# A change to a kernel

A Trainium2 kernel in raw Bass. Each change is traced through the code before it is run; then its result is given, and at the end why.

## The inputs

From the reference program:

~~~python
kernel_name = 'mk_xattn_seq_d2_seqx_r4_f3f353'
~~~

The reference program's inputs, by name, type and shape:

~~~text
x: float32 [8, 100, 512]
ctx_2048: float32 [8, 361, 512]
L0_xattn_w_q: float32 [512, 512]
L0_xattn_w_k: float32 [512, 512]
L0_xattn_w_v: float32 [512, 512]
L0_xattn_w_o: float32 [512, 512]
L0_xattn_alpha: float32 []
L1_xattn_ln1_scale: float32 [512]
L1_xattn_ln1_offset: float32 [512]
L1_xattn_wq1: float32 [512, 2048]
L1_xattn_bq1: float32 [2048]
L1_xattn_wk1: float32 [512, 2048]
L1_xattn_bk1: float32 [2048]
L1_xattn_wv1: float32 [512, 2048]
L1_xattn_bv1: float32 [2048]
L1_xattn_wo1: float32 [2048, 512]
L1_xattn_bo1: float32 [512]
L1_xattn_bias_k1: float32 [1, 1, 16, 128]
L1_xattn_bias_v1: float32 [1, 1, 16, 128]
L1_xattn_ln2_scale: float32 [512]
L1_xattn_ln2_offset: float32 [512]
L1_xattn_wq2: float32 [512, 2048]
L1_xattn_bq2: float32 [2048]
L1_xattn_wk2: float32 [512, 2048]
L1_xattn_bk2: float32 [2048]
L1_xattn_wv2: float32 [512, 2048]
L1_xattn_bv2: float32 [2048]
L1_xattn_wo2: float32 [2048, 512]
L1_xattn_bo2: float32 [512]
L1_xattn_bias_k2: float32 [1, 1, 16, 128]
L1_xattn_bias_v2: float32 [1, 1, 16, 128]
L1_xattn_ln_mlp_scale: float32 [512]
L1_xattn_ln_mlp_offset: float32 [512]
L1_xattn_w_fc1: float32 [512, 2048]
L1_xattn_b_fc1: float32 [2048]
L1_xattn_w_fc2: float32 [2048, 512]
L1_xattn_b_fc2: float32 [512]
~~~

## The kernel

This version passes the check below. Parts that the changes do not touch are left out, as marked.

~~~python
from contextlib import ExitStack
import numpy as np
import concourse.bass as bass
from concourse import mybir
F32 = mybir.dt.float32
F32R = mybir.dt.float32r
ACT = mybir.ActivationFunctionType
ALU = mybir.AluOpType
AX_X = mybir.AxisListType.X
P = 128
B, L, D = 8, 100, 512
S = 361
T = S + 1
H = 16
DC = D // P
HALVES = 2
TURNS = HALVES
NB = B // HALVES
N = NB * L
NQ = N // 2
CH = 121
CHUNKS = [(0, CH), (CH, CH), (2 * CH, T - 2 * CH)]
LAYERS = 2
FB = 16
EPS = 1e-5
HEAD_SCALE = float(P) ** -0.5
FULL_SCALE = float(D) ** -0.5
BQ, BK, BV, BIAS_K, BIAS_V = range(5)
SCALE_COL, OFFSET_COL, RES_COL = range(3)
BLK = 125
SLOTS = 5
RING = SLOTS * L
BLOCKS = [(j * BLK, min(BLK, H * L - j * BLK)) for j in range(-(-H * L // BLK))]
UNITS = [(0, 1), (2, 3), (4, 5), (6, 7), (8, 9), (10, 11, 12)]
WIDE = 350
PT_STEP = BLK + 1
# ... lines 37 to 42 stand in the diff
    (1, 1, "a"): "v0", (1, 1, "b"): "v1", (1, 2, "a"): "q5 o0", (1, 2, "b"): "q6 k5", (1, 3, "a"): "o1 k6",
    (2, 0, "b"): "q7 v2 v3 o2 k7 v4", (2, 1, "a"): "o3", (2, 1, "m"): "q8", (2, 1, "b"): "o4",
    (2, 2, "a"): "k8", (2, 2, "b"): "q9", (2, 3, "a"): "k9",
# ... lines 46 to 56 stand in the diff
ORDER = [piece for place in PLACES for piece in pieces(place)]
W_AT = {piece: i for i, piece in enumerate(ORDER)}
OUTPUTS = {"q": 1, "k": DC, "v": 1, "o": DC}
R_AT = {piece: sum(OUTPUTS[kind] for kind, _ in ORDER[:i]) for i, piece in enumerate(ORDER)}
R_LAYER = sum(OUTPUTS[kind] for kind, _ in ORDER)
W_LAYER = len(ORDER)
WBUFS = 4
# ... lines 64 to 77 stand in the diff
T_AT = {at: i for i, at in enumerate(TURNED)}
S_AT = {at: i for i, at in enumerate(SCORED)}
S_LAYER = len(S_AT)
PARTS = [2 if len(unit) == 2 else DC for unit in UNITS]
U_AT = {(k, b): sum(PARTS[kk] for kk, _ in STEPS[:i]) for i, (k, b) in enumerate(STEPS)}
U_LAYER = sum(PARTS[k] for k, _ in STEPS)
def made_in_order():
    def products(place):
        return [("y", R_AT[piece] + m) for piece in pieces(place) for m in range(OUTPUTS[piece[0]])]
    def attended(k, b):
        return [("u", U_AT[k, b] + part) for part in range(PARTS[k])]
    order, before = products("start"), []
# ... lines 90 to 96 stand in the diff
def made_before_turn(k, b, x):
    done = len(pieces("start"))
    for kk, bb in STEPS:
        after = {"a": len(pieces((kk, bb, "a"))), "m": len(pieces((kk, bb, "m"))), "b": len(pieces((kk, bb, "b")))}
        if (kk, bb) == (k, b) and x == 0:
            return done + after["a"] + after["m"]
        if (kk, bb) == (k, b) and x < len(UNITS[k]) - 1:
            return done + sum(after.values())
        done += sum(after.values())
        if (kk, bb) == (k, b):
# ... lines 107 to 114 stand in the diff
    p0_d = nc.dram_tensor("p0_scratch", (HALVES * LAYERS, NB, H * L), F32).ap()
    with ExitStack() as ctx:
        def sb(name, shape, dt=F32, stack=ctx):
            return stack.enter_context(nc.sbuf_tensor(name, shape, dt))
        def split(name, shape, stack=ctx):
            return sb(name + "_hi", shape, F32R, stack), sb(name + "_lo", shape, F32R, stack)
        def sem(name):
            return ctx.enter_context(nc.semaphore(name))
        ident = sb("ident", [P, P])
        mean_w = sb("mean_w", [P, P])
# ... lines 125 to 135 left out
        w0_hi, w0_lo = split("w0", [P, DC, LAYERS * H])
        s0_cols = sb("s0_cols", [P, len(BLOCKS), NB])
# ... lines 138 to 152 left out
        with ExitStack() as single:
# ... lines 154 to 167 left out
            vo_hi, vo_lo = split("w_vo", [P, DC, D], single)
# ... lines 169 to 174 left out
        with ExitStack() as mlp:
            x_next = sb("x_next", [P, DC, N], F32, mlp)
            sb("before_norm_too", [P, DC * (RING - N)], F32, mlp)
            sb("norm_space", [P, 2 * 9 * NQ], F32, mlp)
            sb("before_g", [P, 2 * N], F32, mlp)
            g_hi, g_lo = split("g", [P, 2, N], mlp)
            mlp_stage2 = sb("mlp_stage2", [P, 2, D], F32, mlp)
            sb("before_w1", [P, NB * RING - 2 * D], F32, mlp)
            w1_hi, w1_lo = split("w1", [P, 2, D], mlp)
            w2_hi, w2_lo = split("w2", [P, 2, D], mlp)
            mlp_stage3 = sb("mlp_stage3", [P, 2, D], F32, mlp)
            sb("before_stages", [P, 3 * NB * RING - 10 * D], F32, mlp)
            mlp_stage = [sb(f"mlp_stage{j}", [P, 2, D], F32, mlp) for j in range(2)] + [mlp_stage2, mlp_stage3]
        a_hi, a_lo = split("a", [P, DC, NB, RING])
        with ExitStack() as layer_start:
            s0_rows = sb("s0_rows", [H, N], F32, layer_start)
# ... lines 191 to 197 stand in the diff
        aside_hi, aside_lo = split("aside", [P, N])
        with ExitStack() as before_layers:
            key_stage = sb("key_stage", [P, KEYS, D], F32, before_layers)
        w_hi, w_lo = zip(*[split(f"wbuf{j}", [P, D]) for j in range(WBUFS)])
        stage = [sb(f"stage{j}", [P, D]) for j in range(STAGES)]
        w0 = sb("w0", [P, DC, LAYERS * H])
        psum = ctx.enter_context(nc.psum_tensor("psum", [P, 8, 512], F32))
        bank = [psum[:, j, :] for j in range(8)]
        S_BANK, PT_BANK, M_BANK = 0, 2, 3
        def sems(names):
            return [sem(n) for n in names.split()]
        const_ready, const0 = sems("const_ready const0")
        alpha_ld, cols_ld, mlp_b_ld = sems("alpha_ld cols_ld mlp_b_ld")
# ... lines 211 to 215 left out
        x_hi_s, x_lo_s, ct_hi_s, ct_lo_s, cr_hi_s, cr_lo_s = sems("x_hi_s x_lo_s ct_hi_s ct_lo_s cr_hi_s cr_lo_s")
        lw_mm, lw_hi, lw_lo, lq_mm, lq_hi, lq_lo, lr_mm, lr_hi, lr_done = sems(
            "lw_mm lw_hi lw_lo lq_mm lq_hi lq_lo lr_mm lr_hi lr_done")
        ls_mm, ls_max, ls_neg, ls_exp, ls_rcp = sems("ls_mm ls_max ls_neg ls_exp ls_rcp")
        lp_mm, lp_hi, lp_lo, lu_mm, lu_copied, lt_mm, lu_hi, lu_lo = sems("lp_mm lp_hi lp_lo lu_mm lu_copied lt_mm lu_hi lu_lo")
        rows_ld, diff_s, diff_out, kw_s, kw_sum, w0_hi_s, w0_s, kdot_s, kdot_done, b0_mm, b0_s = sems(
            "rows_ld diff_s diff_out kw_s kw_sum w0_hi_s w0_s kdot_s kdot_done b0_mm b0_s")
        kb_ld = [sem(f"kb_ld{j}") for j in range(KEYS)]
        late_ld = sem("late_ld")
        norm_ld, n_mean, n_cen, n_sq, n_var, n_sd, n_rstd, n_scaled, n_hi, n_lo = sems(
            "norm_ld n_mean n_cen n_sq n_var n_sd n_rstd n_scaled n_hi n_lo")
# ... lines 227 to 233 stand in the diff
        s_mm, s_col, s_max, s_exp, s_rcp, s_norm = sems("s_mm s_col s_max s_exp s_rcp s_norm")
        pt_mm, pt_hi, pt_lo, u_mm, u_hi, u_lo = sems("pt_mm pt_hi pt_lo u_mm u_hi u_lo")
        mstage_ld = [sem(f"mstage_ld{j}") for j in range(4)]
        w1_hi_s, w2_hi_s, w1_ready, w2_ready = sems("w1_hi_s w2_hi_s w1_ready w2_ready")
        g_mm, g_gelu, g_hi_s, g_lo_s, m_mm, m_add = sems("g_mm g_gelu g_hi_s g_lo_s m_mm m_add")
        landed = sem("landed")
        def wait(eng, s, count):
            if count > 0:
                eng.wait_ge(s, count)
        def chunk(ap, c):
            return ap[:, c * P:(c + 1) * P]
        def attended(turn):
            return ((h_hi, h_lo), (x1_hi, x1_lo))[turn]
# ... lines 247 to 250 left out
        def p0_written(s):
            return 16 * (s // 2 + 1)
        def slot(h):
            return slice(h % SLOTS * L, (h % SLOTS + 1) * L)
        def columns(ap):
            return ap.rearrange("p (b q) -> p b q", q=L)
        def made_queries(h):
# ... lines 258 to 263 stand in the diff
            f0, f1 = BLOCKS[UNITS[k][0]][0], sum(BLOCKS[UNITS[k][-1]])
            turn = min(f1, (f0 // RING + 1) * RING)
            return [(0, turn - f0, ring(f0, turn - f0))] + [(turn - f0, f1 - f0, ring(turn, f1 - turn))] * (f1 > turn)
        def pt_columns(k, x):
            f0, rows = BLOCKS[UNITS[k][x]]
            start = f0 - BLOCKS[UNITS[k][0]][0]
            return slice(start, start + rows)
        def later_out(j, turn, m):
            n = (0, DC, 2 * DC)[j + turn] + m
            return n, bank[1 + n % 3][:, 0:N]
# ... lines 274 to 276 left out
        def mean_of(j, n):
            return bank[5 + n if j == BETWEEN else n][:, 0:NQ]
        def var_of(j, n):
            return bank[5 + n][:, NQ:N] if j == BETWEEN else bank[2 + n][:, 0:NQ]
        def made_bank(kind, n):
            return bank[M_BANK + (M_AT[kind, n] + 2) % MBUFS]
# ... lines 283 to 290 left out
        def _(sp):
# ... lines 292 to 296 left out
            def load_stage(use, src):
                sp.dma_start(stage[use % STAGES][:, :], src).then_inc(stage_ld[use % STAGES], 16)
            def load_key_weights(i):
                wait(sp, kw_s, i - KEYS + 1)
                sp.dma_start(kb[i % KEYS][:, :], diff_d[i].partition_broadcast(P)).then_inc(kb_ld[i % KEYS], 16)
                sp.dma_start(key_stage[:, i % KEYS, :], head_w_d[i * 4 + KINDS.index("q")]).then_inc(kb_ld[i % KEYS], 16)
            def load_late_key_weights(i):
                sp.wait_ge(kw_sum, i)
                sp.dma_start(kb_late[:, :], diff_d[i].partition_broadcast(P)).then_inc(late_ld, 16)
                sp.dma_start(key_stage_late[:, :], head_w_d[i * 4 + KINDS.index("q")]).then_inc(late_ld, 16)
            def load_weights(ph, i):
                kind, h = ORDER[i]
                wait(sp, stage_free, ph * W_LAYER + i - STAGES + 1)
# ... lines 310 to 342 left out
            for i in range(2):
                load_weights(0, i)
            some_key_weights(KEYS_BEFORE - 9)
# ... lines 346 to 353 stand in the diff
                  .then_inc(p0_ld[g % P0_BUFS], 16)
            for half in range(HALVES):
                for l in range(LAYERS):
                    ph = half * LAYERS + l
                    early = WBUFS + STAGES
# ... lines 359 to 362 left out
                    wait(sp, s_col, ph * S_LAYER)
                    sp.dma_start(s0_d.rearrange("(h n) -> h n", n=N), s0_rows[:, :]).then_inc(s0_out, 16)
                    sp.wait_ge(s0_out, ph * 16 + 16)
                    whole = len(BLOCKS) - 1
                    rows0 = s0_d[0:whole * BLK * NB].rearrange("(j p b) -> p j b", p=BLK, b=NB)
                    rows1 = s0_d[whole * BLK * NB:H * N].rearrange("(p b) -> p b", b=NB)
                    sp.dma_start(s0_cols[0:112, 0:whole, :], rows0[0:112]).then_inc(s0_ld, 16)
# ... lines 370 to 383 stand in the diff
                        for i in range(early):
                            load_weights(ph + 1, i)
                for fb in range(FB):
                    if fb == 0:
                        sp.wait_ge(u_mm, (ph + 1) * U_LAYER)
                    elif fb == 2:
                        sp.wait_ge(y_mm, (ph + 1) * R_LAYER)
# ... lines 391 to 405 left out
        def _(pool):
# ... lines 407 to 418 left out
            def key_diff():
# ... lines 420 to 422 left out
                nc.gpsimd.tensor_tensor(dv_cols[:, :], cols[:, BIAS_V, :], cols[:, BV, :], ALU.subtract).then_inc(dv_s, 1)
# ... lines 424 to 426 left out
            def key_weights(i):
# ... lines 428 to 430 left out
                wait(pool, kw_sum, i - len(kw) + 1)
                nc.gpsimd.tensor_tensor(kw[i % len(kw)][:, :, :], key_stage[:, i % KEYS, :].rearrange("p (c k) -> p c k", k=P),
                                        kb[i % KEYS][:, :].unsqueeze(1).broadcast_to((P, DC, P)), ALU.mult).then_inc(kw_s, 1)
            def split_weights(ph, i):
                use = ph * W_LAYER + i
                held = stage[use % STAGES][:, :]
                hi, lo = w_hi[i % WBUFS][:, :], w_lo[i % WBUFS][:, :]
                pool.wait_ge(stage_ld[use % STAGES], use // STAGES * 16 + 16)
                if i >= WBUFS:
                    user = ORDER[i - WBUFS]
                    pool.wait_ge(y_mm, ph * R_LAYER + R_AT[user] + OUTPUTS[user[0]])
                elif ph > 0:
                    user = ORDER[W_LAYER - WBUFS + i]
                    pool.wait_ge(y_mm, (ph - 1) * R_LAYER + R_AT[user] + OUTPUTS[user[0]])
                copy(hi, held).then_inc(w_hi_s, 1)
                pool.wait_ge(w_hi_s, ph * W_LAYER + i + 1)
                nc.gpsimd.tensor_tensor(lo, held, hi.bitcast(F32), ALU.subtract).then_inc(stage_free, 1)
# ... lines 448 to 467 left out
            for half in range(HALVES):
# ... lines 469 to 476 left out
                pool.wait_ge(y_mm, ph * R_LAYER + R_AT["v", H - 1] + 1)
# ... lines 478 to 497 left out
        def _(pe):
            def mm3(out, a_h, a_l, x_hi, x_lo, start=True, stop=True):
                pe.matmul(out, a_h, x_hi, start=start, stop=False)
                pe.matmul(out, a_h, x_lo, start=False, stop=False)
                return pe.matmul(out, a_l, x_hi, start=False, stop=stop)
# ... lines 503 to 521 left out
            def single_head():
# ... lines 523 to 535 left out
                def queries1(m):
                    n, out = later_out(0, 0, m)
                    pe.wait_ge(x_lo_s, 2)
                    wait(pe, lr_done, n - 2)
                    product(out, lambda c: chunk(qk_hi[:, c, :], m), lambda c: chunk(qk_lo[:, c, :], m),
                            lambda c: x1_hi[:, c, :], lambda c: x1_lo[:, c, :]).then_inc(lr_mm, 1)
                def some_outputs(turn, m, b0, b1):
                    n, out = later_out(1, turn, m)
                    u_hi, u_lo = attended(turn)
                    pe.wait_ge(lu_lo, turn * NB + b1)
# ... lines 546 to 553 left out
                def scores0(g):
                    turn, b = divmod(g, NB)
# ... lines 556 to 558 left out
                    wait(pe, ls_exp, g - 1)
# ... lines 560 to 564 left out
                def turn_probs0(g):
# ... lines 566 to 568 left out
                    wait(pe, lp_lo, g)
# ... lines 570 to 572 left out
                def attend0(g):
# ... lines 574 to 578 left out
                    wait(pe, lu_copied, g)
# ... lines 580 to 583 left out
                def turned(g):
                    pe.wait_ge(lu_copied, g + 1)
                    wait(pe, lu_lo, g)
# ... lines 587 to 625 left out
                turned(4)
                attend0(5)
                scores0(7)
                turned(5)
# ... lines 630 to 633 left out
                turned(6)
# ... lines 635 to 637 left out
                turned(7)
# ... lines 639 to 644 left out
            def mean_sums(j, x, added):
                for c in range(DC):
                    added(c)
                    for n in range(2):
# ... lines 649 to 657 stand in the diff
                else:
                    keep_busy(BUSY_AT_CENTRE)
                for n in range(2):
                    for c in range(DC):
                        pe.wait_ge(n_sq, n_chunks(j, n, c))
                        mm = pe.matmul(var_of(j, n), mean_w[:, :], sq[:, n, c, :], start=(c == 0), stop=(c == DC - 1))
                    mm.then_inc(n_var, 1)
            def layer(half, l):
                ph = half * LAYERS + l
                j = norm_at(half, l)
                if j != BETWEEN:
# ... lines 669 to 673 left out
                    keep_busy(BUSY_AT_ROOTS)
                def free_bank(kind, n):
                    at = M_AT[kind, n] - MBUFS
                    if at >= 0:
                        user, before = MADE[at]
                        if user == "y":
                            pe.wait_ge(y_done, ph * R_LAYER + before + 1)
                        else:
                            pe.wait_ge(u_lo, ph * U_LAYER + before + 1)
                    return made_bank(kind, n)
                def output(kind, h, m=0):
                    return free_bank("y", R_AT[kind, h] + m)[:, 0:N]
# ... lines 686 to 697 left out
                def first_queries(h, n):
                    hi, lo = weights("q", h)
                    done = product_of_norm(output("q", h)[:, piece(n)], lambda c: chunk(hi, c), lambda c: chunk(lo, c), j, n)
                    if n == 1:
                        done.then_inc(y_mm, 1)
                def queries(h):
                    hi, lo = weights("q", h)
                    product(output("q", h), lambda c: chunk(hi, c), lambda c: chunk(lo, c),
                            lambda c: h_hi[:, c, :], lambda c: h_lo[:, c, :]).then_inc(y_mm, 1)
                def through_keys(h):
                    hi, lo = weights("k", h)
                    pe.wait_ge(y_done, ph * R_LAYER + R_AT["q", h] + 1)
                    q_hi, q_lo = made_queries(h)
                    for m in range(DC):
                        mm3(output("k", h, m), chunk(hi, m), chunk(lo, m), q_hi, q_lo).then_inc(y_mm, 1)
                def values(h):
                    k = UNIT_OF[h]
                    last = ph * U_LAYER + U_AT[k, NB - 1]
                    hi, lo = weights("v", h)
                    out = output("v", h)
                    for c in range(DC):
                        if c % (DC // PARTS[k]) == 0:
                            pe.wait_ge(u_lo, last + c * PARTS[k] // DC + 1)
                        mm = mm3(out, chunk(hi, c), chunk(lo, c), a_hi[:, c, :, slot(h)], a_lo[:, c, :, slot(h)],
                                 start=(c == 0), stop=(c == DC - 1))
                    mm.then_inc(y_mm, 1)
# ... lines 724 to 732 stand in the diff
                def scores(k, b, x):
                    i = S_AT[k, b, x]
                    f0, rows = BLOCKS[UNITS[k][x]]
                    last_head = (f0 + rows - 1) // L
                    pe.wait_ge(y_done, ph * R_LAYER + R_AT["k", last_head] + DC)
                    wait(pe, s_exp, ph * S_LAYER + i - 1)
                    ctx_b = slice(b * T, (b + 1) * T)
                    product(bank[S_BANK + i % 2][0:rows, 0:T], lambda c: a_hi[:, c, b, ring(f0, rows)],
                            lambda c: a_lo[:, c, b, ring(f0, rows)], lambda c: c_hi[:, c, ctx_b],
                            lambda c: c_lo[:, c, ctx_b]).then_inc(s_mm, 1)
                def turn_probs(k, b, x):
                    i = S_AT[k, b, x]
                    rows = BLOCKS[UNITS[k][x]][1]
                    pe.wait_ge(s_norm, ph * S_LAYER + i + 1)
                    turn = ph * S_LAYER + T_AT[k, b, x]
# ... lines 748 to 753 stand in the diff
                    mm.then_inc(pt_mm, 1)
                def attend(k, b):
                    wide = BLOCKS[UNITS[k][-1]][0] + BLOCKS[UNITS[k][-1]][1] - BLOCKS[UNITS[k][0]][0]
                    pe.wait_ge(pt_lo, ph * S_LAYER + T_AT[k, b, len(UNITS[k]) - 1] + 1)
                    per = DC // PARTS[k]
                    for m in range(DC):
# ... lines 760 to 763 left out
                        for t, (_, rows) in enumerate(CHUNKS):
                            mm = mm3(out, chunk(r_hi[0:rows, 3 * b + t, :], m), chunk(r_lo[0:rows, 3 * b + t, :], m),
# ... lines 766 to 774 left out
                run_pieces("start", 2)
                pe.wait_ge(ct_lo_s, (TURNS + 2 * half) * NB)
                pe.wait_ge(cr_lo_s, (TURNS + half) * NB)
                before = None
                for k, b in STEPS:
                    last = None if before is None else (*before, len(UNITS[before[0]]) - 1)
# ... lines 781 to 788 left out
                    elif k in LATE and b == 1:
                        run_pieces((k, b, "a"))
                        scores(k, b, 1)
                        turn_probs(*last)
                        run_pieces((k, b, "m"))
                        attend(*before)
                        turn_probs(k, b, 0)
                        run_pieces((k, b, "b"))
                    else:
                        scores(k, b, 0)
                        if before is not None:
                            turn_probs(*last)
                        run_pieces((k, b, "a"))
                        scores(k, b, 1)
                        if before is not None:
                            attend(*before)
                        turn_probs(k, b, 0)
                        run_pieces((k, b, "b"))
                        if len(UNITS[k]) == 3 and b == 0:
                            turn_probs(k, b, 1)
                            scores(k, b, 2)
                        elif len(UNITS[k]) == 3:
                            scores(k, b, 2)
                            turn_probs(k, b, 1)
# ... lines 813 to 819 stand in the diff
                ph = half * LAYERS + LAYERS - 1
                j = norm_at(half, LAYERS)
                again = half + 1 < HALVES
# ... lines 823 to 827 left out
                else:
                    keep_busy(BUSY_AT_ROOTS)
                def first_hidden(fb, n):
                    pe.wait_ge(w1_ready, half * FB + fb + 1)
                    done = product_of_norm(bank[fb % 2][:, piece(n)], lambda c: chunk(w1_hi[:, fb % 2, :], c),
                                           lambda c: chunk(w1_lo[:, fb % 2, :], c), j, n)
                    if n == 1:
                        done.then_inc(g_mm, 1)
                def hidden(fb):
                    pe.wait_ge(w1_ready, half * FB + fb + 1)
                    pe.wait_ge(g_lo_s, half * FB + fb - 1)
                    product(bank[fb % 2][:, 0:N], lambda c: chunk(w1_hi[:, fb % 2, :], c),
                            lambda c: chunk(w1_lo[:, fb % 2, :], c), lambda c: h_hi[:, c, :], lambda c: h_lo[:, c, :])\
# ... lines 841 to 862 left out
        def _(act):
# ... lines 864 to 873 left out
            def single_head():
# ... lines 875 to 878 left out
                def weights_hi(j):
                    for g in range(j * DC, j * DC + DC):
                        act.wait_ge(lw_mm, g + 1)
                        copy((qk_hi, vo_hi)[j][:, g % DC, :], bank[g]).then_inc(lw_hi, 1)
                def queries0_hi(m):
                    act.wait_ge(lq_mm, m + 1)
                    copy(q2_hi[:, m, :], bank[m][:, 0:N]).then_inc(lq_hi, 1)
# ... lines 886 to 889 left out
                def exp0(g):
                    act.wait_ge(ls_neg, g + 1)
                    wait(act, lp_mm, g - 1)
# ... lines 893 to 895 left out
                def probs0_hi(g):
                    act.wait_ge(lp_mm, g + 1)
                    wait(act, lu_mm, g - 1)
                    copy(p0_hi[0:CH, g % 2, :, :].rearrange("p t q -> p (t q)"), bank[6][0:CH, 0:3 * L]).then_inc(lp_hi, 1)
                def rows_of(g):
                    act.wait_ge(lu_mm, g + 1)
                    act.wait_ge(ls_rcp, g + 1)
                    wait(act, lt_mm, g - 1)
# ... lines 904 to 980 left out
            def norm_roots(j):
                for n in range(2):
                    act.wait_ge(n_var, n_pieces(j, n))
                    nc.scalar.activation(var_of(j, n), var_of(j, n), ACT.Sqrt, bias=eps_col[:, :]).then_inc(n_sd, 1)
            def norm_hi(j):
                for n in range(2):
                    for c in range(DC):
                        act.wait_ge(n_scaled, n_chunks(j, n, c))
                        nc.scalar.activation(h_hi[:, c, piece(n)], cen[:, n, c, :], ACT.Identity,
                                             bias=norm_p[:, j % (LAYERS + 1), c, OFFSET_COL:OFFSET_COL + 1]).then_inc(n_hi, 1)
            def layer(half, l):
# ... lines 992 to 1003 left out
                def bias_row():
                    act.wait_ge(s0_mm, ph * 2 + 2)
                    act.wait_ge(b0_s, 1)
                    nc.scalar.activation(s0_rows[:, :].rearrange("h (q b) -> h b q", b=NB),
                                         bank[PT_BANK][0:H, 0:N].rearrange("h (b q) -> h b q", q=L), ACT.Identity,
                                         bias=s0_bias[:, l:l + 1], scale=HEAD_SCALE).then_inc(s0_row, 1)
                def made(kind, h, m=0):
                    n = R_AT[kind, h] + m
                    act.wait_ge(y_mm, ph * R_LAYER + n + 1)
                    return columns(made_bank("y", n)[:, 0:N])
                def bias_of(kind, h):
                    return cols[:, kind, l * H + h:l * H + h + 1]
                def queries_hi(h):
                    if ph == 0 and h == ASIDE[0]:
                        act.wait_ge(kw_sum, LAYERS * H)
                    nc.scalar.activation(made_queries(h)[0], made("q", h), ACT.Identity, bias=bias_of(BQ, h))\
                        .then_inc(y_hi, 1)
                def through_keys_hi(h):
                    for m in range(DC):
# ... lines 1023 to 1030 stand in the diff
                        if kind != "o":
                            {"q": queries_hi, "k": through_keys_hi, "v": values_hi}[kind](h)
                def exps(k, b, x):
                    i = S_AT[k, b, x]
                    rows = BLOCKS[UNITS[k][x]][1]
                    act.wait_ge(s_max, ph * S_LAYER + i + 1)
                    if i >= 2:
# ... lines 1038 to 1046 stand in the diff
                def probs_hi(k, b, x):
                    i = T_AT[k, b, x]
                    rows = BLOCKS[UNITS[k][x]][1]
                    act.wait_ge(pt_mm, ph * S_LAYER + i + 1)
# ... lines 1051 to 1059 stand in the diff
                        act.wait_ge(u_mm, ph * U_LAYER + U_AT[k, b] + part + 1)
                        wide = ring_parts(k)[-1][1]
                        held = made_bank("u", U_AT[k, b] + part)[:, 0:per * wide].rearrange("p (m q) -> p m q", q=wide)
                        for c0, c1, to in ring_parts(k):
                            kept = copy(a_hi[:, part * per:(part + 1) * per, b, to], held[:, :, c0:c1])
# ... lines 1065 to 1068 left out
                wait(act, landed, half * (DC * 16) + 16)
                run_pieces("start", 2)
                before = None
                for k, b in STEPS:
                    last = None if before is None else (*before, len(UNITS[before[0]]) - 1)
# ... lines 1074 to 1108 stand in the diff
                def w1_high(k):
                    act.wait_ge(mstage_ld[k % 4], half * (FB // 4 * 16) + k // 4 * 16 + 16)
                    if k >= 2:
# ... lines 1112 to 1128 left out
                for fb in range(FB):
# ... lines 1130 to 1135 left out
                    copy(g_hi[:, fb % 2, :], bank[fb % 2][:, 0:N]).then_inc(g_hi_s, 1)
# ... lines 1137 to 1160 left out
        def _(dve):
# ... lines 1162 to 1164 left out
            def low_biased(out, value, bias, hi):
                return nc.vector.scalar_tensor_tensor(out=out, in0=value, scalar=bias, in1=hi.bitcast(F32), op0=ALU.add,
                                                      op1=sub)
# ... lines 1168 to 1194 left out
            def single_head():
                def weights_lo(j):
                    for g in range(j * DC, j * DC + DC):
                        dve.wait_ge(lw_hi, g + 1)
                        low((qk_lo, vo_lo)[j][:, g % DC, :], bank[g], (qk_hi, vo_hi)[j][:, g % DC, :]).then_inc(lw_lo, 1)
                def queries0_lo(m):
                    dve.wait_ge(lq_hi, m + 1)
                    low(q2_lo[:, m, :], bank[m][:, 0:N], q2_hi[:, m, :]).then_inc(lq_lo, 1)
# ... lines 1203 to 1206 left out
                def maxima0(g):
                    st = stats[0:L, g % 2, :]
                    dve.wait_ge(ls_mm, g + 1)
                    nc.vector.reduce_max(st[:, 0:1], bank[4 + g % 2][0:L, 1:T], AX_X).then_inc(ls_max, 1)
                    dve.wait_ge(ls_max, g + 1)
                    nc.vector.tensor_scalar(st[:, 1:2], st[:, 0:1], -FULL_SCALE, None, ALU.mult).then_inc(ls_neg, 1)
                def reciprocal0(g):
                    st = stats[0:L, g % 2, :]
                    dve.wait_ge(ls_exp, g + 1)
                    wait(dve, lu_copied, g - 1)
# ... lines 1217 to 1334 left out
            def add(out, value, x, l, m, first):
                if first:
                    bias = norm_p[:, l, m, RES_COL:RES_COL + 1]
                    return nc.vector.scalar_tensor_tensor(out=out, in0=value, scalar=bias, in1=x, op0=ALU.add, op1=ALU.add)
                return nc.vector.tensor_tensor(out, value, x, ALU.add)
            def layer(half, l):
# ... lines 1341 to 1343 left out
                def made(kind, h, m=0):
                    n = R_AT[kind, h] + m
                    return columns(made_bank("y", n)[:, 0:N])
                def hi_made(kind, h, m=0):
                    at = W_AT[kind, h]
                    dve.wait_ge(y_hi, ph * (R_LAYER - H * DC) + sum(OUTPUTS[x] for x, _ in ORDER[:at] if x != "o") + m + 1)
                def bias_of(kind, h):
                    return cols[:, kind, l * H + h:l * H + h + 1]
                def queries_lo(h):
                    hi_made("q", h)
                    q_hi, q_lo = made_queries(h)
                    low_biased(q_lo, made("q", h), bias_of(BQ, h), q_hi).then_inc(y_done, 1)
                def through_keys_lo(h):
                    for m in range(DC):
                        hi_made("k", h, m)
# ... lines 1359 to 1365 stand in the diff
                    nc.vector.scalar_tensor_tensor(out=made("v", h), in0=p0_b[:, g % P0_BUFS, :, :],
# ... lines 1367 to 1373 stand in the diff
                        n = ph * R_LAYER + R_AT["o", h] + m
                        if ORDER[W_AT["o", h] - 1][0] == "o":
                            dve.wait_ge(y_done, n - DC + 1)
                        dve.wait_ge(y_mm, n + 1)
                        add(columns(xT[:, m, :]), made("o", h, m), columns(xT[:, m, :]), l, m, h == 0).then_inc(y_done, 1)
                def run_pieces(place):
                    for kind, h in pieces(place):
                        {"q": queries_lo, "k": through_keys_lo, "v": values_lo, "o": add_output}[kind](h)
                def maxima(k, b, x):
                    j = UNITS[k][x]
                    i = S_AT[k, b, x]
                    rows = BLOCKS[j][1]
                    dve.wait_ge(s_mm, ph * S_LAYER + i + 1)
                    scored = bank[S_BANK + i % 2][0:rows, 0:T]
                    nc.vector.tensor_copy(scored[:, 0:1], s0_cols[0:rows, j, b:b + 1]).then_inc(s_col, 1)
                    dve.wait_ge(s_col, ph * S_LAYER + i + 1)
                    nc.vector.tensor_reduce(stats[0:rows, i % 2, 0:1], scored, AX_X, ALU.max, negate=True).then_inc(s_max, 1)
                def normalise(k, b, x):
                    i = S_AT[k, b, x]
                    rows = BLOCKS[UNITS[k][x]][1]
                    st = stats[0:rows, i % 2, :]
                    dve.wait_ge(s_exp, ph * S_LAYER + i + 1)
                    nc.vector.reciprocal(st[:, 3:4], st[:, 2:3]).then_inc(s_rcp, 1)
                    dve.wait_ge(s_rcp, ph * S_LAYER + i + 1)
                    nc.vector.tensor_scalar(prob[0:rows, i % 2, :], prob[0:rows, i % 2, :], st[:, 3:4], None, ALU.mult)\
                        .then_inc(s_norm, 1)
                def probs_lo(k, b, x):
                    i = T_AT[k, b, x]
                    rows = BLOCKS[UNITS[k][x]][1]
                    dve.wait_ge(pt_hi, ph * S_LAYER + i + 1)
# ... lines 1404 to 1409 stand in the diff
                        dve.wait_ge(u_hi, ph * U_LAYER + U_AT[k, b] + part + 1)
                        wide = ring_parts(k)[-1][1]
                        held = made_bank("u", U_AT[k, b] + part)[:, 0:per * wide].rearrange("p (m q) -> p m q", q=wide)
                        for c0, c1, to in ring_parts(k):
                            kept = low(a_lo[:, part * per:(part + 1) * per, b, to], held[:, :, c0:c1],
                                       a_hi[:, part * per:(part + 1) * per, b, to])
                        kept.then_inc(u_lo, 1)
                run_pieces("start")
                dve.wait_ge(s0_ld, (ph + 1) * 48)
                before = None
                for k, b in STEPS:
                    last = None if before is None else (*before, len(UNITS[before[0]]) - 1)
                    if k in LATE and b == 0:
                        maxima(k, b, 0)
                        probs_lo(*last)
# ... lines 1425 to 1427 left out
                        attended_lo(*before)
                        probs_lo(k, b, 0)
                        run_pieces((k, b, "b"))
# ... lines 1431 to 1441 left out
                    else:
# ... lines 1443 to 1446 left out
                        run_pieces((k, b, "a"))
# ... lines 1448 to 1451 left out
                        if before is not None:
                            attended_lo(*before)
                        probs_lo(k, b, 0)
                        run_pieces((k, b, "b"))
                        if len(UNITS[k]) == 3 and b == 0:
# ... lines 1457 to 1459 left out
                        elif len(UNITS[k]) == 3:
# ... lines 1461 to 1464 left out
                        late_key_sums(next(keys))
                    if ph == 0 and (k, b) == (3, 2):
                        key_parts(1)
# ... lines 1468 to 1473 stand in the diff
                again = half + 1 < HALVES
                norm_dve(norm_at(half, LAYERS))
                def half_columns_lo(b, part):
# ... lines 1477 to 1480 left out
                def gate_lo(fb):
                    dve.wait_ge(g_hi_s, half * FB + fb + 1)
                    low(g_lo[:, fb % 2, :], bank[fb % 2][:, 0:N], g_hi[:, fb % 2, :]).then_inc(g_lo_s, 1)
                gate_lo(0)
                for fb in range(FB):
                    last = fb == FB - 1
                    if not last:
                        gate_lo(fb + 1)
                    for m in range(DC):
                        dve.wait_ge(m_mm, (half * FB + fb) * DC + m + 1)
                        add((y_out if last else xT)[:, m, :], mlp_out(m), xT[:, m, :], LAYERS, m, fb == 0).then_inc(m_add, 1)
                    if again and fb in CTX_COLUMNS_LO_AT:
                        half_columns_lo(*divmod(CTX_COLUMNS_LO_AT.index(fb), 2))
                    if again and fb in CENTRED_AFTER:
                        norm_centre(BETWEEN, x_next, CENTRED_AFTER.index(fb))
# ... lines 1496 to 1507 left out
            nc.vector.memset(mean_w[:, :], 1.0 / D).then_inc(const_ready, 1)
# ... lines 1509 to 1513 left out
            dve.wait_ge(dv_s, 1)
# ... lines 1515 to 1562 left out
~~~

## The check

Each version is built for the chip and then run in the instruction-level simulator with its race detector on. The run must end, and the outputs must be finite and agree with the reference within bounds. A version can fail by a data race, a semaphore race, a deadlock, NaN or inf, wrong values, a read of memory that it has not written, or a refusal by the build. The simulator fills memory that was never written with NaN and refuses most reads of bytes that still belong to an earlier tile.

## Change 1, to the kernel above

~~~diff
--- before.py
+++ after.py
@@ -37,6 +37,7 @@
 STEPS = [(k, b) for k in range(len(UNITS)) for b in range(NB)]
 LATE = (2, 4)
 ASIDE = (7, 12, 15)
+VALUES_WITH = {10: 11}
 PIECES = {
     "start": "q0 q1 k0 q2 k1 k2",
     (0, 0, "a"): "q3", (0, 1, "a"): "k3", (0, 1, "b"): "q4", (0, 2, "a"): "k4",
@@ -46,11 +47,11 @@
     (3, 1, "a"): "v5", (3, 1, "b"): "v6", (3, 2, "a"): "q10 o5", (3, 2, "b"): "q11 k10", (3, 3, "a"): "o6 k11",
     (4, 0, "b"): "q12 v7 v8 o7 k12 v9", (4, 1, "a"): "o8", (4, 1, "m"): "q13", (4, 1, "b"): "o9",
     (4, 2, "a"): "k13", (4, 2, "b"): "q14", (4, 3, "a"): "k14",
-    (5, 0, "b"): "v10 q15 o10 k15 v11",
-    "last turn": "o11",
+    (5, 0, "b"): "q15 v11 v10 k15",
+    "last turn": "o10", "last split": "o11",
     "end": "v12 v13 v14 o12 v15 o13 o14 o15",
 }
-PLACES = ["start"] + [(k, b, place) for k, b in STEPS for place in "amb"] + ["last turn", "end"]
+PLACES = ["start"] + [(k, b, place) for k, b in STEPS for place in "amb"] + ["last turn", "last split", "end"]
 KINDS = "qkvo"
 def pieces(place):
     return [(word[0], int(word[1:])) for word in PIECES.get(place, "").split()]
@@ -64,14 +65,14 @@
 P0_BUFS = 3
 KEYS = 7
 LATE_KEYS_AT = {(0, 1): "ab", (0, 2): "ab", (0, 3): "ab", (1, 0): "ab", (1, 1): "ab"}
-LATE_KEYS_BEHIND = {8: 1, 12: 1, 14: 2, 15: 5, 16: 1}
+LATE_KEYS_BEHIND = {8: 1, 12: 1, 14: 4, 15: 3, 16: 1}
 KEYS_BEFORE = LAYERS * H - len("".join(LATE_KEYS_AT.values()))
 CTX_COLUMNS_AT = (4, 6, 8, 10)
 CTX_ROWS_AT = (5, 7, 9, 12)
 CTX_COLUMNS_LO_AT = (6, 7, 8, 9, 10, 11, 12, 13)
 CENTRED_AFTER, SQUARED_AFTER, SQUARES_AFTER = (0, 1), (1, 2), 2
 ROOTS_AFTER, INVERTED_AFTER, SCALED_AFTER = 3, 4, 5
-BUSY_AT_CENTRE, BUSY_AT_ROOTS, BUSY_AT_LAST_TURN = 2, 9, 6
+BUSY_AT_CENTRE, BUSY_AT_ROOTS = 2, 9
 STAGES = 2
 TURNED = [(k, b, x) for k, b in STEPS for x in range(len(UNITS[k]))]
 SCORED = sorted(TURNED, key=lambda at: (at[0], *((at[2], at[1]) if at[0] in LATE and at[1] < 2 else (2, at[1])), at[2]))
@@ -90,7 +91,7 @@
     for k, b in STEPS:
         order += products((k, b, "a")) + products((k, b, "m")) + before + products((k, b, "b"))
         before = attended(k, b)
-    return order + products("last turn") + before + products("end")
+    return order + products("last turn") + products("last split") + before + products("end")
 MADE = made_in_order()
 M_AT = {made: i for i, made in enumerate(MADE)}
 MBUFS = 5
@@ -107,8 +108,10 @@
             return done
     return done
 UNIT_OF = [next(k for k, unit in enumerate(UNITS) if sum(BLOCKS[unit[-1]]) >= (h + 1) * L) for h in range(H)]
+VALUES = [h for kind, h in ORDER if kind == "v"]
 LAST_BLOCK_OF = [(UNIT_OF[h], NB - 1, UNITS[UNIT_OF[h]].index((h * L + L - 1) // BLK)) for h in range(H)]
-P0_READ_AT = [made_before_turn(*LAST_BLOCK_OF[h]) + WBUFS + STAGES for h in range(H)]
+P0_FREED_BY = [VALUES[max(VALUES.index(h) - P0_BUFS, 0)] for h in range(H)]
+P0_READ_AT = [max(made_before_turn(*LAST_BLOCK_OF[h]), W_AT["v", P0_FREED_BY[h]] + 1) + WBUFS for h in range(H)]
 def build(nc, xT_d, ctxT_d, ctx_d, l0w_d, alpha_d, head_w_d, cols_d, rows_d, norm_d, mlp_w_d, mlp_b_d, out_d):
     s0_d = nc.dram_tensor("s0_scratch", (H * N,), F32).ap()
     diff_d = nc.dram_tensor("diff_scratch", (LAYERS * H, P), F32).ap()
@@ -191,7 +194,8 @@
         pT_hi, pT_lo = split("pT", [P, 3, WIDE])
         prob = sb("prob", [P, 2, T])
         p0_b = sb("p0_b", [P, P0_BUFS, NB, L])
-        sb("before_late", [P, NB * RING + 2 * 2 * P - P0_BUFS * N])
+        p0_row = sb("p0_row", [P, 2, BLK])
+        sb("before_late", [P, NB * RING + 2 * 2 * P - P0_BUFS * N - 2 * BLK])
         with ExitStack() as before_aside:
             key_stage_late = sb("key_stage_late", [P, D], F32, before_aside)
             kb_late = sb("kb_late", [P, P], F32, before_aside)
@@ -227,7 +231,7 @@
         stage_ld = [sem(f"stage_ld{j}") for j in range(STAGES)]
         w_hi_s, stage_free = sems("w_hi_s stage_free")
         s0_mm, s0_row, s0_out, s0_ld = sems("s0_mm s0_row s0_out s0_ld")
-        dv_s, p0_add = sems("dv_s p0_add")
+        dv_s, p0_add, p0_kept = sems("dv_s p0_add p0_kept")
         p0_out = [sem(f"p0_out{j}") for j in range(2)]
         p0_ld = [sem(f"p0_ld{j}") for j in range(P0_BUFS)]
         y_mm, y_hi, y_done = sems("y_mm y_hi y_done")
@@ -258,6 +262,10 @@
             if h in ASIDE:
                 return columns(aside_hi[:, :]), columns(aside_lo[:, :])
             return a_hi[:, DC - 1, :, slot(h)], a_lo[:, DC - 1, :, slot(h)]
+        def made_values(h):
+            if h in VALUES_WITH:
+                return a_hi[:, 1, :, slot(VALUES_WITH[h])], a_lo[:, 1, :, slot(VALUES_WITH[h])]
+            return a_hi[:, 0, :, slot(h)], a_lo[:, 0, :, slot(h)]
         def ring(f, rows):
             return slice(f % RING, f % RING + rows)
         def ring_parts(k):
@@ -346,8 +354,8 @@
             sp.wait_ge(lr_done, 2 * DC)
             sp.dma_start(out_d[1], x0_out[:, :, :]).then_inc(landed, 16)
             def load_first_probs(ph, h):
-                g = ph * H + h
-                s = ph * S_LAYER + S_AT[LAST_BLOCK_OF[h]]
+                g = ph * H + VALUES.index(h)
+                s = ph * S_LAYER + T_AT[LAST_BLOCK_OF[h]]
                 sp.wait_ge(p0_out[s % 2], p0_written(s))
                 wait(sp, p0_add, g - P0_BUFS + 1)
                 sp.dma_start(p0_b[:, g % P0_BUFS, :, :], p0_d[ph, :, h * L:(h + 1) * L].partition_broadcast(P))\
@@ -370,14 +378,14 @@
                     sp.dma_start(s0_cols[112:BLK, 0:whole, :], rows0[112:BLK]).then_inc(s0_ld, 16)
                     sp.dma_start(s0_cols[0:BLOCKS[whole][1], whole, :], rows1).then_inc(s0_ld, 16)
                     for i in range(early, W_LAYER):
-                        for h in range(H):
+                        for h in VALUES:
                             if P0_READ_AT[h] == i:
                                 load_first_probs(ph, h)
                         load_weights(ph, i)
                         if ph == 0:
                             for _ in range(LATE_KEYS_BEHIND.get(i, 0)):
                                 load_late_key_weights(next(keys))
-                    for h in range(H):
+                    for h in VALUES:
                         if P0_READ_AT[h] >= W_LAYER:
                             load_first_probs(ph, h)
                     if l + 1 < LAYERS:
@@ -649,9 +657,9 @@
                         mm = pe.matmul(mean_of(j, n), mean_w[:, :], x[:, c, piece(n)], start=(c == 0), stop=(c == DC - 1))
                         if c == DC - 1:
                             mm.then_inc(n_mean, 1)
-            def keep_busy(count, out=bank[4]):
+            def keep_busy(count):
                 for _ in range(count):
-                    pe.matmul(out[:, 0:P], mean_w[:, :], mean_w[:, :], start=True, stop=True)
+                    pe.matmul(bank[4][:, 0:P], mean_w[:, :], mean_w[:, :], start=True, stop=True)
             def square_sums(j):
                 if j == BETWEEN:
                     pe.wait_ge(n_cen, n_chunks(j, 1, DC - 1))
@@ -724,9 +732,9 @@
                 def project(h):
                     hi, lo = weights("o", h)
                     pe.wait_ge(y_done, ph * R_LAYER + R_AT["v", h] + 1)
+                    v_hi, v_lo = made_values(h)
                     for m in range(DC):
-                        mm3(output("o", h, m), chunk(hi, m), chunk(lo, m), a_hi[:, 0, :, slot(h)], a_lo[:, 0, :, slot(h)])\
-                            .then_inc(y_mm, 1)
+                        mm3(output("o", h, m), chunk(hi, m), chunk(lo, m), v_hi, v_lo).then_inc(y_mm, 1)
                 def run_pieces(place, start=0):
                     for kind, h in pieces(place)[start:]:
                         {"q": queries, "k": through_keys, "v": values, "o": project}[kind](h)
@@ -748,6 +756,7 @@
                     if T_AT[k, b, x] == 0:
                         pe.wait_ge(s0_row, ph + 1)
                     wait(pe, pt_lo, turn)
+                    wait(pe, p0_kept, turn)
                     for t, (t0, t_rows) in enumerate(CHUNKS):
                         mm = pe.transpose(bank[PT_BANK][0:t_rows, t * PT_STEP:t * PT_STEP + rows],
                                           prob[0:rows, i % 2, t0:t0 + t_rows], ident[0:rows, 0:rows])
@@ -813,7 +822,7 @@
                     before = k, b
                 run_pieces("last turn")
                 turn_probs(*before, len(UNITS[before[0]]) - 1)
-                keep_busy(BUSY_AT_LAST_TURN, bank[S_BANK + S_LAYER % 2])
+                run_pieces("last split")
                 attend(*before)
                 run_pieces("end")
             def mlp_block(half):
@@ -1023,8 +1032,8 @@
                         nc.scalar.activation(a_hi[:, m, :, slot(h)], made("k", h, m), ACT.Copy, scale=HEAD_SCALE)\
                             .then_inc(y_hi, 1)
                 def values_hi(h):
-                    act.wait_ge(p0_add, ph * H + h + 1)
-                    nc.scalar.activation(a_hi[:, 0, :, slot(h)], made("v", h), ACT.Identity, bias=bias_of(BV, h))\
+                    act.wait_ge(p0_add, ph * H + VALUES.index(h) + 1)
+                    nc.scalar.activation(made_values(h)[0], made("v", h), ACT.Identity, bias=bias_of(BV, h))\
                         .then_inc(y_hi, 1)
                 def run_pieces(place, start=0):
                     for kind, h in pieces(place)[start:]:
@@ -1038,9 +1047,6 @@
                         act.wait_ge(pt_mm, ph * S_LAYER + T_AT[SCORED[i - 2]] + 1)
                     else:
                         wait(act, pt_mm, ph * S_LAYER)
-                    s = ph * S_LAYER + i
-                    if s >= 2:
-                        act.wait_ge(p0_out[s % 2], p0_written(s - 2))
                     st = stats[0:rows, i % 2, :]
                     nc.scalar.activation(prob[0:rows, i % 2, :], bank[S_BANK + i % 2][0:rows, 0:T], ACT.Exp,
                                          bias=st[:, 0:1], accum_out=st[:, 2:3]).then_inc(s_exp, 1)
@@ -1051,9 +1057,11 @@
                     turned = bank[PT_BANK][0:CH, 0:3 * PT_STEP].rearrange("p (t q) -> p t q", q=PT_STEP)[:, :, 0:rows]
                     wait(act, u_mm, ph * U_LAYER + U_AT[k, b])
                     copy(pT_hi[0:CH, :, pt_columns(k, x)], turned).then_inc(pt_hi, 1)
-                    s = ph * S_LAYER + S_AT[k, b, x]
-                    f0 = BLOCKS[UNITS[k][x]][0]
-                    act.dma_start(p0_d[ph, b, f0:f0 + rows], prob[0:rows, S_AT[k, b, x] % 2, 0:1]).then_inc(p0_out[s % 2], 16)
+                def send_first_row(k, b, x):
+                    s = ph * S_LAYER + T_AT[k, b, x]
+                    f0, rows = BLOCKS[UNITS[k][x]]
+                    act.wait_ge(p0_kept, s + 1)
+                    act.dma_start(p0_d[ph, b, f0:f0 + rows], p0_row[0:1, s % 2, 0:rows]).then_inc(p0_out[s % 2], 16)
                 def attended_hi(k, b):
                     per = DC // PARTS[k]
                     for part in range(PARTS[k]):
@@ -1074,35 +1082,44 @@
                     if k in LATE and b == 0:
                         probs_hi(*last)
                         exps(k, b, 0)
+                        send_first_row(*last)
                         exps(k, b + 1, 0)
                         attended_hi(*before)
                         probs_hi(k, b, 0)
                         run_pieces((k, b, "b"))
+                        send_first_row(k, b, 0)
                         exps(k, b, 1)
                     elif k in LATE and b == 1:
                         run_pieces((k, b, "a"))
                         probs_hi(*last)
                         run_pieces((k, b, "m"))
+                        send_first_row(*last)
                         attended_hi(*before)
                         probs_hi(k, b, 0)
                         exps(k, b, 1)
+                        send_first_row(k, b, 0)
                         run_pieces((k, b, "b"))
                     else:
                         if before is not None:
                             probs_hi(*last)
                         exps(k, b, 0)
+                        if before is not None:
+                            send_first_row(*last)
                         run_pieces((k, b, "a"))
                         exps(k, b, 1)
                         if before is not None:
                             attended_hi(*before)
                         probs_hi(k, b, 0)
                         run_pieces((k, b, "b"))
+                        send_first_row(k, b, 0)
                         if len(UNITS[k]) == 3:
                             probs_hi(k, b, 1)
                             exps(k, b, 2)
+                            send_first_row(k, b, 1)
                     before = k, b
                 run_pieces("last turn")
                 probs_hi(*before, len(UNITS[before[0]]) - 1)
+                send_first_row(*before, len(UNITS[before[0]]) - 1)
                 attended_hi(*before)
                 run_pieces("end")
             def mlp_block(half):
@@ -1359,7 +1376,7 @@
                         low_scaled(a_lo[:, m, :, slot(h)], made("k", h, m), HEAD_SCALE, a_hi[:, m, :, slot(h)])\
                             .then_inc(y_done, 1)
                 def values_lo(h):
-                    g = ph * H + h
+                    g = ph * H + VALUES.index(h)
                     n = R_AT["v", h]
                     dve.wait_ge(y_mm, ph * R_LAYER + n + 1)
                     dve.wait_ge(p0_ld[g % P0_BUFS], g // P0_BUFS * 16 + 16)
@@ -1367,7 +1384,8 @@
                                                    scalar=dv_cols[:, l * H + h:l * H + h + 1], in1=made("v", h),
                                                    op0=ALU.mult, op1=ALU.add).then_inc(p0_add, 1)
                     hi_made("v", h)
-                    low_biased(a_lo[:, 0, :, slot(h)], made("v", h), bias_of(BV, h), a_hi[:, 0, :, slot(h)])\
+                    v_hi, v_lo = made_values(h)
+                    low_biased(v_lo, made("v", h), bias_of(BV, h), v_hi)\
                         .then_inc(y_done, 1)
                 def add_output(h):
                     for m in range(DC):
@@ -1404,6 +1422,10 @@
                     turned = bank[PT_BANK][0:CH, 0:3 * PT_STEP].rearrange("p (t q) -> p t q", q=PT_STEP)[:, :, 0:rows]
                     wait(dve, u_mm, ph * U_LAYER + U_AT[k, b])
                     low(pT_lo[0:CH, :, pt_columns(k, x)], turned, pT_hi[0:CH, :, pt_columns(k, x)]).then_inc(pt_lo, 1)
+                    s = ph * S_LAYER + i
+                    if s >= 2:
+                        dve.wait_ge(p0_out[s % 2], p0_written(s - 2))
+                    nc.vector.tensor_copy(p0_row[0:1, s % 2, 0:rows], turned[0:1, 0, :]).then_inc(p0_kept, 1)
                 def attended_lo(k, b):
                     per = DC // PARTS[k]
                     for part in range(PARTS[k]):
@@ -1468,6 +1490,7 @@
                     before = k, b
                 run_pieces("last turn")
                 probs_lo(*before, len(UNITS[before[0]]) - 1)
+                run_pieces("last split")
                 attended_lo(*before)
                 run_pieces("end")
             def mlp_block(half):
~~~

### Trace

1. The diff, hunk by hunk.
 - `VALUES_WITH = {10: 11}` is added.
 - PIECES reorders unit 5 to "q15 v11 v10 k15", moves o10 to "last turn" and puts o11 in a new "last split"; MADE gains that place.
 - LATE_KEYS_BEHIND becomes 14:4, 15:3.
 - `BUSY_AT_LAST_TURN` and its `keep_busy` go.
 - `VALUES`, `P0_FREED_BY` and a new `P0_READ_AT` appear.
 - SBUF `p0_row` is cut out of the filler `before_late`; semaphore `p0_kept` is added.
 - `made_values` is added and used by PE, ACT and DVE.
 - `load_first_probs` uses `VALUES.index(h)` and `T_AT`, and the SP loops run over VALUES.
 - PE transposes wait on `p0_kept`; `exps` loses its `p0_out` wait.
 - The p0_d DMA moves into `send_first_row` and reads `p0_row`, which DVE fills in `probs_lo`.

2. Piece numbers. From the printed PIECES: start 0–5, q3 6, k3 7, q4 8, k4 9, v0 10, v1 11, …, k9 29, v5 30, v6 31, …, k11 37, q12 38, v7 39, v8 40, v9 43, k14 49, q15 50, v11 51, v10 52, k15 53, o10 54, o11 55, v12 56, …, o15 63. W_LAYER stays 64. VALUES is 0..9, 11, 10, 12..15.

3. `made_values(10)`. RING is 500, so slot(10) is columns 0–99 and slot(11) is 100–199. k15 overwrites slot(15), columns 0–99, in all chunks. Does v10 survive until o10? It goes to chunk 1 of slot(11). v11 reads that chunk, but ACT writes only after `y_mm` for v10, and the Trainium skill's TensorE page says matmuls complete in program order, so v11's reads are over. Unit 5 occupies ring columns 250–499 and 0–99, so nothing overwrites columns 100–199 before o10 and o11 read them. `project` waits on `y_done` for v10 and v11. This closes.

4. Last split. PE runs o10, the transpose, o11, attend. DVE adds o10, runs `probs_lo`, adds o11, then runs `attended_lo`. ACT skips "o" pieces, so its missing "last split" call loses nothing. MADE places o10's four, o11's four, then the u parts, matching both engines. With five banks, o11's products wait on entries that DVE releases before or during o10's adds. No cycle.

5. p0_row contents. `turned[0:1, 0, :]` is partition 0 of chunk 0, which is probability column 0 over the block's rows, the values the old DMA took from `prob[..., 0:1]`. VectorE may read PSUM and write SBUF. A [1, 125] row goes into 125 DRAM elements. `p0_row` takes 250 floats and the filler gives up 250, so growth is at most padding.

6. PT_BANK reuse. DVE reads the bank once more after `pt_lo`. The next transpose has `wait(pe, p0_kept, turn)`, so PE cannot overwrite early. ACT's next read waits on that transpose. `exps` no longer needs the DMA wait, because the DMA no longer reads `prob`; `pt_mm` for SCORED[i-2] still guards the slot.

7. p0_row reuse and semaphores. DVE waits `p0_out[s%2]` >= p0_written(s-2) before writing slot s%2. The sends follow T_AT order: last, x=0, then x=1 in unit 5. S_LAYER is 52, so parity carries across phases. Each parity has one DMA in flight at a time, since send s waits on p0_kept(s+1), which DVE posts after p0_out(s-2). Could ACT's send block a DVE that waits on ACT? send(s-2) precedes `probs_hi(s)` in every printed branch, and each send follows the `probs_hi` that DVE needs. Some DVE lines are left out; the printed ones show `probs_lo(*last)` directly after maxima in the LATE branch.

8. P0_READ_AT for deadlock. h=0 and h=1: max(10, 11)+4 = 15. Weights 0–14 and late keys 1–6 are then issued, and their turns lie in steps (0,3) and (1,0). The sixth late key belongs to (0,3) "b", so the new 14:4 provides what DVE needs before those turns. Middle: h=7, 8, 9 give 42, with p0_add thresholds up to 7, which v6 (31) supplies. Last: h=12, 13, 14 give 58 and h=15 gives 61; its threshold of 13 is v12 (56), already loaded. No cycle in the printed lines.

9. What SP waits on before reading p0_d. `load_first_probs` reads `p0_d[ph, :, h * L:(h + 1) * L]` but waits only on `p0_out[s % 2]` for the head's last block. Heads that span two blocks need the other parity as well. Head 1 spans blocks 0 and 1; SP has just waited for (0,3,0) on behalf of head 0. Heads 3, 6, 8 and 13 are covered the same way by 2, 5, 7 and 12, which come first in VALUES.

10. Heads 10 and 11. Head 11 is rows 1100–1199: block 8 (1000–1124) and block 9 (1125–1249). Its last block is (4,3,1), T_AT 39, parity 1. Block 8 for batch 3 is (4,3,0), T_AT 38, parity 0. Both heads get P0_READ_AT = 50+4 = 54, and `for h in VALUES` issues head 11 first. So head 11's load waits for DMA 39, and the wait for DMA 38 comes only afterwards, with head 10.

11. Does something else order DMA 38's write before that read? DVE's copy for s=39 waits on p0_out[1] for s=37, not 38. ACT's send 39 waits on `p0_kept`, which orders the copies, not DMA 38's completion. SP's preceding `load_weights(53)` carries stage_free back to split 51 and y_mm of piece 47, which says nothing of DMA 38. DMA 36 is covered by DVE's wait before copy 38, so the exposed bytes are rows 1100–1124 of batch 3. The Trainium skill's DMA page says completion is not FIFO per issuing engine and that only the completion semaphore orders a dependent DMA. The issue on ACT's queue therefore does not close it.

12. Weighing. Buffers, banks and step order close. The unordered pair is ACT's p0_d write for (4,3,0) and SP's broadcast read for head 11, in every phase, caused by the v11/v10 swap. DMA 38 starts well earlier, so the values would probably be right; an ordering check should still flag the pair. The forecast is a data race on p0_d, with some doubt over how the detector treats DMAs of one queue.

Verdict before the run: it fails with a data race (chance of passing: 23 in 100).

### Result

The version passed the check. It also gave the right result on a Trainium2 chip.

## Why change 1 passed

A near version deadlocked:

~~~text
DeadlockException: Deadlock detected!
simulate(): machine quiescent with 14 timeline(s) still parked — deadlock:
  Core 0: DVE waits for ACT, ACT waits for DVE.
  Core 0: DVE is stuck at I-22020 (TensorScalarPtr, kernel.py:1181): y_hi (Sem198) is 86 and must be >= 87. ACT I-17837 (Activation, kernel.py:1034) would add 1, but comes 1 instruction after I-17836, where ACT is stuck; 297 more instructions would add to it.
  Core 0: ACT is stuck at I-17836 (EventSemaphore, just before kernel.py:1034): p0_add (Sem190) is 11 and must be >= 12. DVE I-22023 (TensorScalarPtr, kernel.py:1381) would add 1, but comes 2 instructions after I-22020, where DVE is stuck; 52 more instructions would add to it.
[cut]
~~~

From that version to this one (the hunks that bear on the fault; 6 others are left out):

~~~diff
--- before.py
+++ after.py
@@ -109,6 +109,8 @@
     return done
 UNIT_OF = [next(k for k, unit in enumerate(UNITS) if sum(BLOCKS[unit[-1]]) >= (h + 1) * L) for h in range(H)]
+VALUES = [h for kind, h in ORDER if kind == "v"]
 LAST_BLOCK_OF = [(UNIT_OF[h], NB - 1, UNITS[UNIT_OF[h]].index((h * L + L - 1) // BLK)) for h in range(H)]
-P0_READ_AT = [made_before_turn(*LAST_BLOCK_OF[h]) + WBUFS + STAGES for h in range(H)]
+P0_FREED_BY = [VALUES[max(VALUES.index(h) - P0_BUFS, 0)] for h in range(H)]
+P0_READ_AT = [max(made_before_turn(*LAST_BLOCK_OF[h]), W_AT["v", P0_FREED_BY[h]] + 1) + WBUFS for h in range(H)]
 def build(nc, xT_d, ctxT_d, ctx_d, l0w_d, alpha_d, head_w_d, cols_d, rows_d, norm_d, mlp_w_d, mlp_b_d, out_d):
     s0_d = nc.dram_tensor("s0_scratch", (H * N,), F32).ap()
@@ -1031,5 +1033,5 @@
                             .then_inc(y_hi, 1)
                 def values_hi(h):
-                    act.wait_ge(p0_add, ph * H + h + 1)
+                    act.wait_ge(p0_add, ph * H + VALUES.index(h) + 1)
                     nc.scalar.activation(made_values(h)[0], made("v", h), ACT.Identity, bias=bias_of(BV, h))\
                         .then_inc(y_hi, 1)
~~~

The easiest place to break is the swap "q15 v11 v10 k15". `p0_add` counts values in the order DVE makes them, so a threshold built from the head number no longer fits. v11 is the eleventh: ten values come before it, and its own add makes `p0_add` 11. The near version's `act.wait_ge(p0_add, ph * H + h + 1)` asks for 12.

The twelfth add belongs to v10. DVE reaches it only after v11's `low_biased`, which waits for y_hi 87. Before v11 the non-"o" outputs are 16 for q, 60 for k and 10 for v, or 86, so the missing increment is ACT's own `values_hi(11)`. That is the printed cycle: y_hi 86 of 87, p0_add 11 of 12. `VALUES.index(h) + 1` gives 11. The rule comes from the code, confirmed by the message. The earlier kernel made values in head order, so `h` was the index.

The p0_d read for head 11 also holds. Sends 38 and 39 are both 125-element rows on ACT's queue. By the Trainium skill's DMA page, equal shapes use the same lowest-numbered engines, and a semaphore increment lands only after that engine's earlier writes. How the simulator orders them is not printed; likely by queue.

The trace in hindsight. Step 11 went wrong. It found correctly that SP waits on DMA 39's semaphore and not on DMA 38's, then used "completion is not FIFO per issuing engine" to leave the pair open. That warning concerns DMAs on different engine sets: a later k = 1 DMA says nothing of an earlier k = 16 one. The engines for the shape in `p0_d[ph, b, f0:f0 + rows]` were not worked out. Blocks 8 and 9 both have 125 rows, so both DMAs use the same engines, and the strongly ordered increment of 39 covers 38's writes. Step 12's forecast rested on this alone.

No step ran `act.wait_ge(p0_add, ph * H + VALUES.index(h) + 1)` for v11. Step 8 counted `p0_add` only for SP's loads. Counting 11 against 11 there would have closed the place where the near version stopped. The piece numbers in step 2 and the load positions in step 8 recount correctly.

To carry over. When a change reorders work counted by one semaphore, recompute every threshold from the new position. Before calling two DMAs of one HWDGE queue unordered, work out from their shapes whether they use the same engines.
